# A change to a kernel

A Trainium2 kernel in raw Bass for eight cores. Each change is traced through the code before it is run; then its result is given, and at the end why.

## The inputs

From the reference program:

~~~python
kernel_name = 'mk_xattn_seq_d2_seqx_r8_3f70e7'
~~~

The reference program's inputs, by name, type and shape, before any split over the cores:

~~~text
x: float32 [32, 64, 256]
ctx_1024: float32 [32, 64, 128]
pos_1xS: int32 [1, 64]
mask_BxS_ik0: int32 [32, 64]
L0_xattn_W_mem: float32 [256, 128]
L0_xattn_W_gate: float32 [256, 512]
L0_xattn_b_gate: float32 [256]
L0_xattn_norm_w: float32 [256]
L1_xattn_ln_in_w: float32 [256]
L1_xattn_ln_post_attn_w: float32 [256]
L1_xattn_ln_post_cross_w: float32 [256]
L1_xattn_v_qkv: float32 [256, 768]
L1_xattn_l_qkv: float32 [256, 768]
L1_xattn_v_dense: float32 [256, 256]
L1_xattn_l_dense: float32 [256, 256]
L1_xattn_cq_w: float32 [256, 128]
L1_xattn_ckv_w: float32 [128, 256]
L1_xattn_cdense_w: float32 [128, 256]
L1_xattn_v_gate: float32 [256, 688]
L1_xattn_v_up: float32 [256, 688]
L1_xattn_v_down: float32 [688, 256]
L1_xattn_l_gate: float32 [256, 688]
L1_xattn_l_up: float32 [256, 688]
L1_xattn_l_down: float32 [688, 256]
~~~

## The kernel

This version passes the check below. Parts that the changes do not touch are left out, as marked.

~~~python
from contextlib import ExitStack
import concourse.bass as bass
from concourse import mybir
F32 = mybir.dt.float32
F32R = mybir.dt.float32r
I32 = mybir.dt.int32
ALU = mybir.AluOpType
ACT = mybir.ActivationFunctionType
AX_X = mybir.AxisListType.X
P = 128
B, S, D, C = 32, 64, 256, 128
CORES = 8
TOK = B * S // CORES
NT = TOK // P
KD = D // P
E = 2
HEADS = 16
HD, CHD = D // HEADS, C // HEADS
PAIRS = HEADS // 2
INNER = 688
FULL = INNER // P
LEFT = INNER - FULL * P
UNITS = FULL + 1
WIDE = 2 * P
PARTS = tuple(min(WIDE, INNER - at) for at in range(0, INNER, WIDE))
EPS = 1e-6
MASKED = -1e30
VB, CVB = 2 * HD + 2, 2 * CHD + 2
GU = 2 * INNER
QKV = 3 * D
STAGE = 8 * P
RING = 5
EPS_COL = D
AT_LN = P + S + 8
AT_TRIG = AT_LN + 3 * KD
AT_POS = AT_TRIG + 2 * HD
AT_MASK = AT_POS + S
FIXED = AT_MASK + 2 * NT
def build_program(nc, a, out):
    with ExitStack() as ctx:
        def sb(name, shape, dt=F32):
            return ctx.enter_context(nc.sbuf_tensor(name, shape, dt))
        def sem(name):
            return ctx.enter_context(nc.semaphore(name))
        def sems(name, n):
            return [sem(f"{name}{k}") for k in range(n)]
        qkv_hi, qkv_lo = sb("qkv_hi", [P, KD, E, QKV], F32R), sb("qkv_lo", [P, KD, E, QKV], F32R)
        gu_hi, gu_lo = sb("gu_hi", [P, KD * E * GU], F32R), sb("gu_lo", [P, KD * E * GU], F32R)
# ... lines 49 to 53 left out
        with (nc.sbuf_tensor("xw", [P, KD * C + KD * TOK], F32) as xw,
              nc.sbuf_tensor("cx", [P, TOK + 2 * C], F32) as cx,
              nc.sbuf_tensor("w_l0", [P, KD * D + 2 * D], F32) as w_l0,
              nc.sbuf_tensor("q0", [P, TOK], F32) as q0,
              nc.sbuf_tensor("p0", [P, 2, P], F32) as p0,
              nc.sbuf_tensor("am", [P, TOK], F32) as am,
              nc.sbuf_tensor("xn", [P, NT * D + D], F32) as xn):
            pass
        h = sb("h", [P, NT, INNER])
        h_hi, h_lo = sb("h_hi", [P, UNITS, TOK], F32R), sb("h_lo", [P, UNITS, TOK], F32R)
        t_hi, t_lo = sb("t_hi", [P, KD, E, TOK], F32R), sb("t_lo", [P, KD, E, TOK], F32R)
        f = sb("f", [P, NT, D + 1])
        res = sb("res", [P, NT, D + 1])
        sm = sb("sm", [P, NT, 2, 512])
        v_tok = sb("v_tok", [P, NT, D])
        q_t = sb("q_t", [P, NT, 2, P])
        kblk = sb("kblk", [P, NT, 2, 2, P])
        vblk = sb("vblk", [P, NT, 2, PAIRS, VB])
# ... lines 72 to 76 left out
        x2_t = sb("x2_t", [P, NT, KD, P])
        cq_t = sb("cq_t", [P, NT, P])
        cctx_n = sb("cctx_n", [P, NT, C])
        cctx_t = sb("cctx_t", [P, NT, P])
# ... lines 81 to 84 left out
        ln = fixed[:, AT_LN:AT_LN + 3 * KD].rearrange("p (n k) -> p n k", n=3)
        trig_tab = fixed[0:S, AT_TRIG:AT_TRIG + 2 * HD]
        pos_i = fixed[0:S, AT_POS:AT_POS + S].bitcast(I32)
        mask_in = fixed[:, AT_MASK:AT_MASK + 2 * NT].bitcast(I32).rearrange("p (n t) -> p n t", n=2)
        ident_r, causal_r = sb("ident_r", [P, P], F32R), sb("causal_r", [P, S], F32R)
        qkv_scale = sb("qkv_scale", [P, KD])
        b_row, ones_row = sb("b_row", [1, D]), sb("ones_row", [1, P])
        mask_is1, pick, pick_half = sb("mask_is1", [P, 2, NT]), sb("pick", [P, E, NT]), sb("pick_half", [P, E, NT])
        pos_f, pos_neg = sb("pos_f", [S, S]), sb("pos_neg", [S, S])
        onehot = sb("onehot", [S, 2, S])
        trig, trig_s = sb("trig", [P, 2, HD]), sb("trig_s", [P, NT, 2, HD])
        top0, sum0 = sb("top0", [P, NT]), sb("sum0", [P, 2, NT])
        top = sb("top", [P, NT, 2, 8])
        inv = sb("inv", [P, NT, PAIRS, 2])
        mean_sq, rms = sb("mean_sq", [P, 4, NT]), sb("rms", [P, 4, NT])
        both, minus_half = sb("both", [P, NT]), sb("minus_half", [P, 1])
        idle = sb("idle", [P, 2 * P], F32R)
        ps = ctx.enter_context(nc.psum_tensor("ps", [P, 8, 512], F32))
# ... lines 103 to 110 left out
        w_cdense, ln_mlp = w_late[:, at_cdense:at_cdense + D], w_late[:, at_cdense + D:]
        def SC(t, c):
            return 4 * t + c
        def G(t):
            return 4 * t + 2
        def H(t):
            return 4 * t + 3
        def part_bank(t, j):
            return (SC(t, 0), SC(t, 1), G(t))[j]
        def turned_bank(t, j):
            return (H(t), SC(t, 0), SC(t, 1))[j]
        SC0, P0T, GM, TRIG, Q0 = SC(0, 0), SC(0, 1), SC(1, 0), SC(1, 1), H(1)
        CK, CV = SC(0, 0), SC(0, 1)
        def tile(t):
            return slice(t * P, (t + 1) * P)
        def inner(n):
            return slice(0, P if n < FULL else LEFT)
        def blocks_of(j):
            return range(2 * j, 2 * j + (2 if j < len(PARTS) - 1 else UNITS - 2 * j))
        def gu_part(w, j, k, e):
            width = 2 * PARTS[j]
            at = KD * E * 2 * WIDE * j + (k * E + e) * width
            return w[:, at:at + width]
        chunks = [(a["w_qkv"][k, e], P, QKV, qkv_hi[:, k, e], qkv_lo[:, k, e]) for k in range(KD) for e in range(E)]
        DENSE_CHUNK = len(chunks)
        chunks += [(a["w_dense"], P, KD * E * D, dense_hi[:, :, :].rearrange("p k n -> p (k n)"),
                    dense_lo[:, :, :].rearrange("p k n -> p (k n)"))]
        GU_CHUNK = len(chunks)
# ... lines 139 to 143 left out
        DOWN_CHUNK = len(chunks)
# ... lines 145 to 149 left out
        def turn(n):
            return n // RING + 1
        def h_part(t, j):
            return h[:, t, j * WIDE:j * WIDE + PARTS[j]]
        def part_count(t, j):
            return t * len(PARTS) + j + 1
        def turned_parts(t, j):
            bank = ps[:, turned_bank(t, j), 0:2 * P].rearrange("p (n c) -> p n c", c=P)
            n = 2 * j
            if j < len(PARTS) - 1:
                return [(h_hi[:, n:n + 2, tile(t)], h_lo[:, n:n + 2, tile(t)], bank)]
            return [(h_hi[:, n, tile(t)], h_lo[:, n, tile(t)], bank[:, 0]),
                    (h_hi[0:LEFT, n + 1, tile(t)], h_lo[0:LEFT, n + 1, tile(t)], bank[0:LEFT, 1])]
        def down_chunk(n):
            return DOWN_CHUNK + (n // 2 if n < FULL else (FULL + 1) // 2)
        xw_in, cx_in, gxf_in, gate_m_in, b_in, xn_in, late_in = (
            sem(n) for n in "xw_in cx_in gxf_in gate_m_in b_in xn_in late_in".split())
        stored = sem("stored")
        raw_in, w_hi_r, w_lo_r = (sems(n, RING) for n in "raw_in w_hi_r w_lo_r".split())
        zeroed, filled, scale_r, cq_w_r = sem("zeroed"), sem("filled"), sem("scale_r"), sem("cq_w_r")
        pos_done, trig_mm, trig_r, gm_mm, gm_r = (sem(n) for n in "pos_done trig_mm trig_r gm_mm gm_r".split())
        mask_set, is1, pick_v, picks, half_r, diag_r = (
            sem(n) for n in "mask_set is1 pick_v picks half_r diag_r".split())
        ck_mm, ck_r, cv_r = sem("ck_mm"), sem("ck_r"), sem("cv_r")
        idle_set = sem("idle_set")
        q0_mm, q0_r, sc0_mm, top0_r, low0_r, exp0_r, sum0_r, inv0_r, p0_r = (
            sem(n) for n in "q0_mm q0_r sc0_mm top0_r low0_r exp0_r sum0_r inv0_r p0_r".split())
        p0t_mm, p0t_r, am_mm, am_r, mcz_mm, tanh_r, gated, fused, g_r = (
            sem(n) for n in "p0t_mm p0t_r am_mm am_r mcz_mm tanh_r gated fused g_r".split())
        sq_r, vsum_r, rms_r, x1_r = sems("sq_r", 4), sem("vsum_r"), sems("rms_r", 4), sem("x1_r")
        ft_mm, ft_hi, ft_lo, qk_mm, v_mm, v_r, vb_r = (
            sem(n) for n in "ft_mm ft_hi ft_lo qk_mm v_mm v_r vb_r".split())
        trigs_r, rope_parts, q_rope, k_rope, qt_mm, kt_mm, qt_r, kb_r = (
            sem(n) for n in "trigs_r rope_parts q_rope k_rope qt_mm kt_mm qt_r kb_r".split())
        strip_mm = sems("strip_mm", 2)
        s_mm, top_r, low_r, exp_r, pt_mm, pt_r = (sems(n, 2) for n in "s_mm top_r low_r exp_r pt_mm pt_r".split())
        pv_mm, inv_r, ctx_r = sems("pv_mm", 2), sems("inv_r", 2), sems("ctx_r", 2)
        ctxt_mm, ctx_hi_r, ctx_lo_r, dense_mm, x2_v, x2_r = (
            sem(n) for n in "ctxt_mm ctx_hi_r ctx_lo_r dense_mm x2_v x2_r".split())
        x2t_mm, x2t_r, cq_mm, cq_r = sem("x2t_mm"), sem("x2t_r"), sem("cq_mm"), sem("cq_r")
        cctxt_mm, cctxt_r, cd_mm, x3_r = sem("cctxt_mm"), sem("cctxt_r"), sem("cd_mm"), sem("x3_r")
        mi_r, mi_hi_r, mi_lo_r, mit_hi_mm, mit_lo_mm, mit_hi_r, mit_lo_r = (
            sem(n) for n in "mi_r mi_hi_r mi_lo_r mit_hi_mm mit_lo_mm mit_hi_r mit_lo_r".split())
        gu_mm, ht_mm, th_r, tg_r, h_r, h_hi_r, h_lo_r, down_mm, y_v, y_r = (
            sem(n) for n in "gu_mm ht_mm th_r tg_r h_r h_hi_r h_lo_r down_mm y_v y_r".split())
        def f32(ap):
            return ap.bitcast(F32)
        block = ctx.enter_context(nc.Block())
        @block.sync
        def _(sp):
            def load_chunk(n):
                src, rows, cols = chunks[n][:3]
                if n >= RING:
                    sp.wait_ge(w_lo_r[n % RING], turn(n - RING))
                sp.dma_start(stage[0:rows, n % RING, 0:cols], src).then_inc(raw_in[n % RING], 16)
            sp.dma_start(xw[:, :], a["xw"]).then_inc(xw_in, 16)
            sp.dma_start(cx[:, :], a["cx"]).then_inc(cx_in, 16)
            sp.dma_start(gxf[:, :], a["gxf"]).then_inc(gxf_in, 16)
            sp.dma_start(w_l0[:, 0:KD * D + D], a["w_gate_m"]).then_inc(gate_m_in, 16)
            sp.dma_start(b_row[:, :], a["b_gate"]).then_inc(b_in, 16)
            load_chunk(0)
            load_chunk(1)
# ... lines 212 to 222 left out
        def _(act):
            def copy(out_, in_, scale=1.0):
                return act.activation(out_, in_, ACT.Copy, scale=scale)
            def split_chunk(n):
                _, rows, cols, hi, _ = chunks[n]
                act.wait_ge(raw_in[n % RING], 16 * turn(n))
                copy(hi, stage[0:rows, n % RING, 0:cols]).then_inc(w_hi_r[n % RING], 1)
            def squares(n, t):
                return (sm[:, t, 0, :], sm[:, t, 1, :], kblk[:, t].rearrange("p m e n -> p (m e n)"),
                        vblk[:, t].rearrange("p b h c -> p (b h c)"))[n]
            def mean_square(n, t, x, width):
                act.activation(squares(n, t)[:, 0:width], x[:, t, 0:width],
                               ACT.Square, scale=float(D) ** -0.5,
                               accum_out=mean_sq[:, n, t:t + 1]).then_inc(sq_r[n], 1)
            def ck_blocks():
                act.wait_ge(ck_mm, 1)
                for m in range(4):
                    last = copy(ckblk[:, m, :], ps[:, CK, 0:TOK], consts[:, 2 + m:3 + m])
                last.then_inc(ck_r, 1)
            def q0_out():
                act.wait_ge(q0_mm, 1)
                copy(q0[:, :], ps[:, Q0, 0:TOK], float(D) ** -0.5).then_inc(q0_r, 1)
            def exp0():
                act.wait_ge(low0_r, 1)
                act.activation(p0[:, 0, :], p0[:, 0, :], ACT.Exp).then_inc(exp0_r, 1)
            def gm_out():
                act.wait_ge(gm_mm, 1)
                copy(w_ctx[:, D:2 * D], ps[:, GM, 0:D]).then_inc(gm_r, 1)
            def p0_t_out():
                act.wait_ge(p0t_mm, 1)
                copy(p0[:, 1, :], ps[:, P0T, 0:P]).then_inc(p0t_r, 1)
            def am_out(t):
                act.wait_ge(am_mm, t + 1)
                copy(am[:, tile(t)], ps[:, H(t), 0:P]).then_inc(am_r, 1)
            def trig_out():
                act.wait_ge(trig_mm, 1)
                copy(trig[:, :, :], ps[:, TRIG, 0:2 * HD]).then_inc(trig_r, 1)
            def mask_tables():
                act.wait_ge(gxf_in, 16)
                copy(ident_r[:, :], ident)
                copy(causal_r[:, :], causal).then_inc(mask_set, 1)
            def diagonals(t):
                act.wait_ge(picks, 1)
                for e in range(E):
                    last = copy(diag[:, t, e, :], ident, pick[:, e, t:t + 1])
                last.then_inc(diag_r, 1)
            def gate(t):
                act.wait_ge(mcz_mm, t + 1)
                act.activation(f[:, t, 0:D], ps[:, G(t), D:2 * D], ACT.Tanh, scale=0.5).then_inc(tanh_r, 1)
            def squares_f(t):
                act.wait_ge(fused, t + 1)
                mean_square(0, t, f, D + 1)
            def squares_g(t):
                act.wait_ge(g_r, t + 1)
                mean_square(1, t, res, D)
            def split_ft(t):
                act.wait_ge(ft_mm, t + 1)
                act.wait_ge(scale_r, 1)
                for k in range(KD):
                    copy(t_hi[:, k, :, tile(t)], ps[:, H(t), k * E * P:(k + 1) * E * P].rearrange("p (e n) -> p e n", e=E),
                         qkv_scale[:, k:k + 1]).then_inc(ft_hi, 1)
            def trig_scale(t):
                act.wait_ge(rms_r[1], t + 1)
                if t == 0:
                    act.wait_ge(trig_r, 1)
                copy(trig_s[:, t], trig[:, :, :], rms[:, 1, t:t + 1]).then_inc(trigs_r, 1)
            def residual(t):
                act.wait_ge(rms_r[0], t + 1)
                copy(res[:, t, 0:D], res[:, t, 0:D], rms[:, 0, t:t + 1]).then_inc(x1_r, 1)
            def values_out(t):
                act.wait_ge(v_mm, t + 1)
                act.wait_ge(rms_r[1], t + 1)
                copy(v_tok[:, t, :], ps[:, H(t), 0:D], rms[:, 1, t:t + 1]).then_inc(v_r, 1)
            def fill_vblk(t):
                act.wait_ge(v_r, t + 1)
                v = v_tok[:, t, :].rearrange("p (h e c) -> p h e c", h=PAIRS, e=2)
                for b in range(2):
                    for e in range(2):
                        last = copy(vblk[64 * e:64 * e + 64, t, b, :, e * HD:(e + 1) * HD], v[64 * b:64 * b + 64, :, e, :])
                last.then_inc(vb_r, 1)
            def q_out(t):
                act.wait_ge(qt_mm, t + 1)
                copy(q_t[:, t, :, :], ps[:, G(t), 0:2 * P]).then_inc(qt_r, 1)
            def probs(t, k, c):
                act.wait_ge(low_r[k], 2 * t + c + 1)
                if k == 1:
                    act.wait_ge(rms_r[2], t + 1)
                x = sm[:, t, c, :]
                act.activation(x, x, ACT.Exp, scale=float(HD) ** -0.5 if k == 0 else rms[:, 2, t:t + 1]
                               ).then_inc(exp_r[k], 1)
            def probs_t_out(t, k, c):
                act.wait_ge(pt_mm[k], 2 * t + c + 1)
                copy(sm[:, t, c, :], ps[:, SC(t, c), :]).then_inc(pt_r[k], 1)
            def ctx_t_out(t):
                act.wait_ge(ctxt_mm, t + 1)
                copy(ctx_hi[:, t], ps[:, G(t), 0:D].rearrange("p (k n) -> p k n", k=KD)).then_inc(ctx_hi_r, 1)
            def squares_x2(t):
                act.wait_ge(x2_r, t + 1)
                mean_square(2, t, res, D + 1)
            def x2_t_out(t):
                act.wait_ge(x2t_mm, t + 1)
                copy(x2_t[:, t], ps[:, G(t), 0:D]).then_inc(x2t_r, 1)
            def cq_out(t):
                act.wait_ge(cq_mm, t + 1)
                copy(cq_t[:, t, :], ps[:, G(t), 2 * P:3 * P], float(CHD) ** -0.5).then_inc(cq_r, 1)
            def cctx_t_out(t):
                act.wait_ge(cctxt_mm, t + 1)
                copy(cctx_t[:, t, :], ps[:, G(t), 3 * P:4 * P]).then_inc(cctxt_r, 1)
            def squares_x3(t):
                act.wait_ge(x3_r, t + 1)
                mean_square(3, t, res, D + 1)
            def mi_high(t):
                act.wait_ge(mi_r, t + 1)
                act.wait_ge(rms_r[3], t + 1)
                copy(mi_hi[:, t, :], f[:, t, 0:D], rms[:, 3, t:t + 1]).then_inc(mi_hi_r, 1)
            def mi_high_out(t):
                act.wait_ge(mit_hi_mm, t + 1)
                copy(t_hi[:, :, :, tile(t)], ps[:, G(t), :].rearrange("p (k e n) -> p k e n", k=KD, e=E)
                     ).then_inc(mit_hi_r, 1)
            def tanh_part(t, j):
                act.wait_ge(gu_mm, part_count(t, j))
                act.activation(h_part(t, j), ps[:, part_bank(t, j), 0:PARTS[j]], ACT.Tanh, scale=0.5).then_inc(th_r, 1)
            def split_h(t, j):
                act.wait_ge(ht_mm, part_count(t, j))
                for hi, _, turned in turned_parts(t, j):
                    last = copy(hi, turned)
                last.then_inc(h_hi_r, 1)
            act.preload_act_table(ACT.Exp)
            q0_out()
            exp0()
            diagonals(0)
            diagonals(1)
            gm_out()
            p0_t_out()
            am_out(0)
            am_out(1)
# ... lines 359 to 437 left out
        def _(dve):
            def split_hi(n):
                _, rows, cols, hi, _ = chunks[n]
                dve.wait_ge(raw_in[n % RING], 16 * turn(n))
                dve.tensor_copy(hi, stage[0:rows, n % RING, 0:cols]).then_inc(w_hi_r[n % RING], 1)
            def split_lo(n):
                _, rows, cols, hi, lo = chunks[n]
                dve.wait_ge(w_hi_r[n % RING], turn(n))
                dve.tensor_tensor(lo, stage[0:rows, n % RING, 0:cols], f32(hi), ALU.subtract).then_inc(w_lo_r[n % RING], 1)
            def lo_part(out_, full, hi_part):
                return dve.tensor_tensor(out_, full, f32(hi_part), ALU.subtract)
            def weighted_sum(out_, in0, factor, in1):
                return dve.scalar_tensor_tensor(out=out_, in0=in0, scalar=factor, in1=in1, op0=ALU.mult, op1=ALU.add)
            def idle_zeros():
                dve.memset(f32(idle[:, :]), 0.0).then_inc(idle_set, 1)
            def fixed_columns():
                for x in (f, res):
                    dve.memset(x[:, :, EPS_COL:EPS_COL + 1], (EPS * D) ** 0.5)
                dve.memset(ones_row[:, :], 1.0).then_inc(zeroed, 1)
            def ones_in_blocks():
                dve.wait_ge(zeroed, 2)
                for e in range(2):
                    dve.memset(vblk[64 * e:64 * e + 64, :, :, :, 2 * HD + e:2 * HD + e + 1], 1.0)
                    last = dve.memset(cvblk[64 * e:64 * e + 64, :, :, :, 2 * CHD + e:2 * CHD + e + 1], 1.0)
                last.then_inc(filled, 1)
            def softmax0_and_picks():
                sc0 = ps[:, SC0, 0:P].rearrange("p (t s) -> p t s", s=S)
                p = p0[:, 0, :].rearrange("p (t s) -> p t s", s=S)
                dve.wait_ge(sc0_mm, 1)
                dve.tensor_reduce(top0[:, :], sc0, AX_X, ALU.max).then_inc(top0_r, 1)
                dve.wait_ge(top0_r, 1)
                dve.tensor_tensor(p, sc0, top0[:, :].unsqueeze(2).to_broadcast([P, NT, S]),
                                  ALU.subtract).then_inc(low0_r, 1)
                dve.wait_ge(gxf_in, 16)
                dve.tensor_scalar(mask_is1[:, :, :], mask_in, 1.0, None, ALU.is_equal).then_inc(is1, 1)
                dve.wait_ge(is1, 1)
                dve.scalar_tensor_tensor(out=pick[:, 0, :], in0=mask_is1[:, 0, :], scalar=consts[:, 6:7],
                                         in1=mask_is1[:, 1, :], op0=ALU.mult, op1=ALU.mult).then_inc(pick_v, 1)
                dve.wait_ge(exp0_r, 1)
                dve.tensor_reduce(sum0[:, 0, :], p, AX_X, ALU.add).then_inc(sum0_r, 1)
                dve.wait_ge(pick_v, 1)
                dve.tensor_scalar(pick[:, 1, :], pick[:, 0, :], -1.0, 1.0, ALU.mult, ALU.add).then_inc(picks, 1)
                dve.wait_ge(sum0_r, 1)
                dve.reciprocal(sum0[:, 1, :], sum0[:, 0, :]).then_inc(inv0_r, 1)
                dve.wait_ge(picks, 1)
                dve.tensor_scalar(pick_half[:, :, :], pick[:, :, :], 0.5, None, ALU.mult).then_inc(half_r, 1)
                dve.wait_ge(inv0_r, 1)
                dve.tensor_tensor(p, p, sum0[:, 1, :].unsqueeze(2).to_broadcast([P, NT, S]), ALU.mult).then_inc(p0_r, 1)
            def positions():
                dve.wait_ge(gxf_in, 16)
                dve.tensor_copy(pos_f[:, :], pos_i).then_inc(pos_done, 1)
                dve.wait_ge(pos_done, 1)
                dve.tensor_scalar(pos_neg[:, :], pos_f[:, :], 0.0, float(S), ALU.is_lt, ALU.mult).then_inc(pos_done, 1)
                dve.wait_ge(pos_done, 2)
                dve.tensor_tensor(pos_f[:, :], pos_f[:, :], pos_neg[:, :], ALU.add).then_inc(pos_done, 1)
                dve.wait_ge(pos_done, 3)
                dve.tensor_scalar(pos_f[:, :], pos_f[:, :], 0.0, float(S - 1), ALU.max, ALU.min).then_inc(pos_done, 1)
                dve.wait_ge(pos_done, 4)
                dve.tensor_scalar(onehot[:, :, :], pos_f[:, :].unsqueeze(1).to_broadcast([S, 2, S]),
                                  consts[0:S, 7:8], None, ALU.is_equal).then_inc(pos_done, 1)
            def fuse(t):
# ... lines 499 to 505 left out
            def weigh(t):
                dve.wait_ge(fused, t + 1)
                dve.wait_ge(xn_in, 16)
                dve.tensor_tensor(res[:, t, 0:D], f[:, t, 0:D], norm0, ALU.mult).then_inc(g_r, 1)
            def split_ft(t):
                dve.wait_ge(ft_hi, KD * (t + 1))
                for k in range(KD):
                    dve.scalar_tensor_tensor(
                        out=t_lo[:, k, :, tile(t)], in0=ps[:, H(t), k * E * P:(k + 1) * E * P].rearrange("p (e n) -> p e n", e=E),
                        scalar=qkv_scale[:, k:k + 1], in1=f32(t_hi[:, k, :, tile(t)]), op0=ALU.mult, op1=ALU.subtract
                    ).then_inc(ft_lo, 1)
            def rotary(t, part):
                dve.wait_ge(trigs_r, t + 1)
                dve.wait_ge(qk_mm, t + 1)
                cols = slice(part * D, (part + 1) * D)
                ra, rb, qk = sm[:, t, 0, cols], ps[:, SC(t, part), 0:D], ps[:, G(t), cols]
                dve.tensor_tensor(ra.rearrange("p (h c) -> p h c", c=HD), qk.rearrange("p (h c) -> p h c", c=HD),
                                  trig_s[:, t, 0, :].unsqueeze(1).to_broadcast([P, HEADS, HD]), ALU.mult)
                q, r = (x.rearrange("p (h e c) -> p h e c", h=HEADS, e=2) for x in (qk, rb))
                for e in range(2):
                    sin = trig_s[:, t, 1, e * HD // 2:(e + 1) * HD // 2]
                    last = dve.tensor_tensor(r[:, :, e, :], q[:, :, 1 - e, :],
                                             sin.unsqueeze(1).to_broadcast([P, HEADS, HD // 2]), ALU.mult)
                last.then_inc(rope_parts, 1)
                dve.wait_ge(rope_parts, 2 * t + (1 if part else 2))
                dve.tensor_tensor(ra, ra, rb, ALU.add).then_inc(k_rope if part else q_rope, 1)
            def k_out(t):
                dve.wait_ge(kt_mm, t + 1)
                k = ps[:, H(t), D:2 * D].rearrange("p (m n) -> p m n", m=2)
                dve.tensor_tensor(kblk[:, t], k.unsqueeze(2).to_broadcast([P, 2, 2, P]),
                                  consts[:, 0:2].unsqueeze(1).unsqueeze(3).to_broadcast([P, 2, 2, P]), ALU.mult).then_inc(kb_r, 1)
            def less_top(t, k, c):
                src = ps[:, SC(t, c), :].rearrange("p (g s) -> p g s", s=S)
                to = sm[:, t, c, :].rearrange("p (g s) -> p g s", s=S)
                highest = top[:, t, c, :]
                dve.wait_ge(s_mm[k], 2 * t + c + 1)
                dve.tensor_reduce(highest, src, AX_X, ALU.max).then_inc(top_r[k], 1)
                dve.wait_ge(top_r[k], 2 * t + c + 1)
                dve.tensor_tensor(to, src, highest.unsqueeze(2).to_broadcast([P, 8, S]),
                                  ALU.subtract).then_inc(low_r[k], 1)
            def context(t, k):
                width, block_, to = ((HD, VB, ctx_n), (CHD, CVB, cctx_n))[k]
                dve.wait_ge(pv_mm[k], t + 1)
                pv = ps[:, H(t), 0:PAIRS * block_].rearrange("p (h c) -> p h c", c=block_)
                dve.reciprocal(inv[:, t, :, :], pv[:, :, 2 * width:block_]).then_inc(inv_r[k], 1)
                dve.wait_ge(inv_r[k], t + 1)
                to = to[:, t, :].rearrange("p (h e c) -> p h e c", h=PAIRS, e=2)
                for e in range(2):
                    last = dve.tensor_tensor(to[:, :, e, :], pv[:, :, e * width:(e + 1) * width],
                                             inv[:, t, :, e:e + 1].to_broadcast([P, PAIRS, width]), ALU.mult)
                last.then_inc(ctx_r[k], 1)
            def cv_blocks():
# ... lines 558 to 564 left out
            def ctx_t_low(t):
                dve.wait_ge(ctx_hi_r, t + 1)
                lo_part(ctx_lo[:, t], ps[:, G(t), 0:D].rearrange("p (k n) -> p k n", k=KD), ctx_hi[:, t]).then_inc(ctx_lo_r, 1)
            def add_dense(t):
                dve.wait_ge(x1_r, t + 1)
# ... lines 570 to 574 left out
            def x3_weigh(t):
                dve.wait_ge(x3_r, t + 1)
                dve.wait_ge(late_in, 16)
                dve.tensor_tensor(f[:, t, 0:D], res[:, t, 0:D], ln_mlp, ALU.mult).then_inc(mi_r, 1)
            def add_cross(t):
                dve.wait_ge(cd_mm, t + 1)
                dve.tensor_tensor(res[:, t, 0:D], ps[:, H(t), 0:D], res[:, t, 0:D], ALU.add).then_inc(x3_r, 1)
            def mi_low(t):
                dve.wait_ge(mi_hi_r, t + 1)
                dve.scalar_tensor_tensor(out=mi_lo[:, t, :], in0=f[:, t, 0:D], scalar=rms[:, 3, t:t + 1],
                                         in1=f32(mi_hi[:, t, :]), op0=ALU.mult, op1=ALU.subtract).then_inc(mi_lo_r, 1)
            def mi_low_out(t):
                dve.wait_ge(mit_lo_mm, t + 1)
                dve.tensor_copy(t_lo[:, :, :, tile(t)], ps[:, H(t), :].rearrange("p (k e n) -> p k e n", k=KD, e=E)
                                ).then_inc(mit_lo_r, 1)
# ... lines 590 to 596 left out
            def h_low(t, j):
                dve.wait_ge(h_hi_r, part_count(t, j))
                for hi, lo, turned in turned_parts(t, j):
                    last = lo_part(lo, turned, hi)
                last.then_inc(h_lo_r, 1)
            def result(t):
# ... lines 603 to 609 left out
                    dve.wait_ge(down_mm, t + 2)
                weighted_sum(y[:, t, :], second, pick_half[:, 1, t:t + 1], res[:, t, 0:D]).then_inc(y_r, 1)
            idle_zeros()
            fixed_columns()
            ones_in_blocks()
            softmax0_and_picks()
            positions()
            split_hi(0)
            split_lo(0)
            split_lo(1)
            fuse(0)
            weigh(0)
            fuse(1)
# ... lines 623 to 674 left out
        def _(pool):
            def split_lo(n):
                _, rows, cols, hi, lo = chunks[n]
                pool.wait_ge(w_hi_r[n % RING], turn(n))
                pool.tensor_tensor(lo, stage[0:rows, n % RING, 0:cols], f32(hi), ALU.subtract).then_inc(w_lo_r[n % RING], 1)
            def root(n, t):
                pool.wait_ge(sq_r[n], t + 1)
                pool.tensor_tensor(rms[:, n, t:t + 1], mean_sq[:, n, t:t + 1], minus_half[:, :], ALU.pow
                                   ).then_inc(rms_r[n], 1)
# ... lines 684 to 691 left out
            def zero_blocks():
                pool.memset(minus_half[:, :], -0.5)
                pool.memset(vblk[:, :, :, :, :], 0.0)
                pool.memset(cvblk[:, :, :, :, :], 0.0).then_inc(zeroed, 1)
            def qkv_scales():
                pool.wait_ge(gxf_in, 16)
                pool.tensor_tensor(qkv_scale[:, :], ln[:, 0, :], ln[:, 2, :], ALU.mult).then_inc(scale_r, 1)
            def cross_q_weights():
                pool.wait_ge(late_in, 16)
                for k in range(KD):
                    last = pool.tensor_tensor(w_cq[:, k * C:(k + 1) * C], w_cq[:, k * C:(k + 1) * C],
                                              ln[:, 1, k:k + 1].to_broadcast([P, C]), ALU.mult)
                last.then_inc(cq_w_r, 1)
# ... lines 705 to 727 left out
        def _(pe):
            def mm(o, lhs, rhs, start=True, stop=True):
                return pe.matmul(o, lhs, rhs, start=start, stop=stop, skip_group_check=True)
            def product(o, lh, ll, rh, rl, start=False, stop=False):
                mm(o, lh, rh, start, False)
                mm(o, lh, rl, False, False)
                return mm(o, ll, rh, False, stop)
            def keep_warm(n, bank):
                for _ in range(n):
                    mm(ps[:, bank, 0:2 * P], idle[:, 0:P], idle[:, :])
            def idle_product(bank):
                mm(ps[:, bank, 0:2 * P], idle[:, 0:P], idle[:, :])
            def warm_start():
                idle_product(H(0))
            def warm_gate():
                idle_product(P0T)
            def warm_scores(t):
                pe.wait_ge(qt_r, t + 1)
                idle_product(G(t))
            def warm_dense(t):
                pe.wait_ge(ctx_lo_r, t + 1)
                idle_product(G(t))
            def warm_cross(t):
                pe.wait_ge(x2_r, t + 1)
                idle_product(H(t))
            def warm_probs(t):
                pe.wait_ge(cq_r, t + 1)
                idle_product(G(t))
            def warm_norm():
                pe.wait_ge(pt_r[1], 1)
                idle_product(SC(0, 0))
            def gate_bias(t):
                pe.wait_ge(zeroed, 2)
                pe.wait_ge(b_in, 16)
                mm(ps[:, G(t), D:2 * D], ones_row[:, :], b_row[:, :], False, False)
            def q0_product():
                pe.wait_ge(xw_in, 16)
                for k in range(KD):
                    last = mm(ps[:, Q0, 0:TOK], w_mem[:, k * C:(k + 1) * C], x_t[:, k, :], k == 0, k == KD - 1)
                last.then_inc(q0_mm, 1)
            def gm_product():
                pe.wait_ge(gate_m_in, 16)
                for k in range(KD):
                    last = mm(ps[:, GM, 0:D], w_mem[:, k * C:(k + 1) * C], w_gate_m[:, k * D:(k + 1) * D], k == 0, k == KD - 1)
                last.then_inc(gm_mm, 1)
            def trig_product():
                pe.wait_ge(pos_done, 5)
                mm(ps[:, TRIG, 0:2 * HD], onehot[:, :, :], trig_tab).then_inc(trig_mm, 1)
            def gate_x(t, k):
                pe.wait_ge(gxf_in, 16)
                z = ps[:, G(t), D:2 * D]
                mm(z, x_t[:, k, tile(t)], w_gate_x[:, k * D:(k + 1) * D], k == 0, False)
            def scores0():
                pe.wait_ge(q0_r, 1)
# ... lines 782 to 787 left out
            def probs0_t():
                pe.wait_ge(p0_r, 1)
                pe.transpose(ps[:, P0T, 0:P], p0[:, 0, :], ident).then_inc(p0t_mm, 1)
# ... lines 791 to 797 left out
            def context_gate(t):
                pe.wait_ge(gm_r, 1)
                pe.wait_ge(am_r, t + 1)
                mm(ps[:, G(t), :], am[:, tile(t)], w_ctx, False, True).then_inc(mcz_mm, 1)
            def ctx_kv():
                pe.wait_ge(late_in, 16)
# ... lines 804 to 808 left out
            def fused_t(t):
                pe.wait_ge(fused, t + 1)
                pe.wait_ge(diag_r, t + 1)
                for k in range(KD):
                    last = mm(ps[:, H(t), k * E * P:(k + 1) * E * P], f[:, t, k * P:(k + 1) * P], f32(diag[:, t]))
                last.then_inc(ft_mm, 1)
            def qkv_high(t, k):
                pe.wait_ge(ft_hi, KD * t + k + 1)
                for e in range(E):
                    pe.wait_ge(w_lo_r[(k * E + e) % RING], turn(k * E + e))
                    mm(ps[:, G(t), :], t_hi[:, k, e, tile(t)], qkv_hi[:, k, e, 0:2 * D], k + e == 0, False)
                    mm(ps[:, G(t), :], t_hi[:, k, e, tile(t)], qkv_lo[:, k, e, 0:2 * D], False, False)
            def qkv_low(t):
                for k in range(KD):
                    pe.wait_ge(ft_lo, KD * t + k + 1)
                    for e in range(E):
                        last = mm(ps[:, G(t), :], t_lo[:, k, e, tile(t)], qkv_hi[:, k, e, 0:2 * D], False, k + e == KD + E - 2)
                last.then_inc(qk_mm, 1)
            def qkv_values(t):
# ... lines 828 to 833 left out
                last.then_inc(v_mm, 1)
            def mask(t, idle_products=0):
                if t == 0:
                    pe.wait_ge(mask_set, 1)
                    pe.wait_ge(am_r, 1)
                keep_warm(idle_products, SC(t, 0))
                for c in range(2):
                    mm(ps[:, SC(t, c), :], ident_r[:, :], causal_r[:, :].unsqueeze(1).to_broadcast([P, 8, S]), True, False)
            def keys_t(t, idle_products=0):
                pe.wait_ge(v_r, t + 1)
                keep_warm(idle_products, H(t))
                pe.wait_ge(k_rope, t + 1)
                for i in range(2, 4):
                    last = pe.transpose(ps[:, H(t), i * P:(i + 1) * P], sm[:, t, 0, i * P:(i + 1) * P], ident)
                last.then_inc(kt_mm, 1)
            def queries_t(t):
                pe.wait_ge(q_rope, t + 1)
                for i in range(2):
                    last = pe.transpose(ps[:, G(t), i * P:(i + 1) * P], sm[:, t, 0, i * P:(i + 1) * P], ident)
                last.then_inc(qt_mm, 1)
            def scores(t):
                pe.wait_ge(qt_r, t + 1)
                pe.wait_ge(kb_r, t + 1)
                for j in range(4):
                    if j >= 2:
                        pe.wait_ge(strip_mm[0], 2 * t + j - 1)
                    for m in range(2):
                        for b in range(2):
                            r, s = slice(32 * j, 32 * j + 32), slice(b * S, (b + 1) * S)
                            at = j // 2 * 2 * P + m * P
                            last = mm(ps[64 * b:64 * b + 64, SC(t, j % 2), at:at + P], q_t[r, t, m, s],
                                      kblk[r, t, m, :, s], False, True)
                    last.then_inc((strip_mm, s_mm)[j // 2][0], 1)
            def cross_scores(t):
                pe.wait_ge(cq_r, t + 1)
                pe.wait_ge(ck_r, 1)
                pe.wait_ge(cv_r, 1)
                for j in range(4):
                    if j >= 2:
                        pe.wait_ge(strip_mm[1], 2 * t + j - 1)
                    for b in range(2):
                        r, s = slice(32 * j, 32 * j + 32), slice(b * S, (b + 1) * S)
                        last = mm(ps[64 * b:64 * b + 64, SC(t, j % 2), j // 2 * 2 * P:(j // 2 + 1) * 2 * P], cq_t[r, t, s],
                                  ckblk[r, :, t * P + b * S:t * P + (b + 1) * S])
                    last.then_inc((strip_mm, s_mm)[j // 2][1], 1)
            def probs_t(t, k, c):
                pe.wait_ge(exp_r[k], 2 * t + c + 1)
                for i in range(4):
                    last = pe.transpose(ps[:, SC(t, c), i * P:(i + 1) * P], sm[:, t, c, i * P:(i + 1) * P], ident)
                last.then_inc(pt_mm[k], 1)
            def values(t, k, c):
                pe.wait_ge(pt_r[k], 2 * t + c + 1)
                if k == 0 and c == 0:
                    pe.wait_ge(filled, 1)
                    pe.wait_ge(vb_r, t + 1)
                blocks, width = ((vblk, VB), (cvblk, CVB))[k]
                for h in range(PAIRS):
                    j, m = (h % 4, h // 4) if k == 0 else (h // 2, h % 2)
                    if j % 2 != c:
                        continue
                    at = j // 2 * 2 * P + m * P
                    for b in range(2):
                        last = mm(ps[64 * b:64 * b + 64, H(t), h * width:(h + 1) * width],
                                  sm[:, t, j % 2, at + b * S:at + (b + 1) * S], blocks[:, t, b, h, :])
                if c == 1:
                    last.then_inc(pv_mm[k], 1)
            def context_t(t):
                pe.wait_ge(ctx_r[0], t + 1)
                for k in range(KD):
                    last = pe.transpose(ps[:, G(t), k * P:(k + 1) * P], ctx_n[:, t, k * P:(k + 1) * P], ident)
                last.then_inc(ctxt_mm, 1)
            def dense(t):
                pe.wait_ge(w_lo_r[DENSE_CHUNK % RING], turn(DENSE_CHUNK))
                pe.wait_ge(ctx_hi_r, t + 1)
                for k in range(KD):
                    mm(ps[:, H(t), :], ctx_hi[:, t, k, :], dense_hi[:, k, :], k == 0, False)
                    mm(ps[:, H(t), :], ctx_hi[:, t, k, :], dense_lo[:, k, :], False, False)
                pe.wait_ge(ctx_lo_r, t + 1)
                for k in range(KD):
                    last = mm(ps[:, H(t), :], ctx_lo[:, t, k, :], dense_hi[:, k, :], False, k == KD - 1)
                last.then_inc(dense_mm, 1)
            def cross_input_t(t):
                pe.wait_ge(x2_r, t + 1)
                for k in range(KD):
                    last = pe.transpose(ps[:, G(t), k * P:(k + 1) * P], res[:, t, k * P:(k + 1) * P], ident)
                last.then_inc(x2t_mm, 1)
            def cross_q(t):
                pe.wait_ge(x2t_r, t + 1)
                pe.wait_ge(cq_w_r, 1)
                for k in range(KD):
                    last = mm(ps[:, G(t), 2 * P:3 * P], w_cq[:, k * C:(k + 1) * C], x2_t[:, t, k, :], k == 0, k == KD - 1)
                last.then_inc(cq_mm, 1)
            def cross_context_t(t):
                pe.wait_ge(ctx_r[1], t + 1)
                pe.transpose(ps[:, G(t), 3 * P:4 * P], cctx_n[:, t, :], ident).then_inc(cctxt_mm, 1)
            def cross_dense(t):
                pe.wait_ge(cctxt_r, t + 1)
                mm(ps[:, H(t), 0:D], cctx_t[:, t, :], w_cdense).then_inc(cd_mm, 1)
            def mlp_input_t(t):
                pe.wait_ge(mi_hi_r, t + 1)
                for k in range(KD):
                    last = mm(ps[:, G(t), k * E * P:(k + 1) * E * P], mi_hi[:, t, k * P:(k + 1) * P], diag[:, t])
                last.then_inc(mit_hi_mm, 1)
                pe.wait_ge(mi_lo_r, t + 1)
                pe.wait_ge(x3_r, t + 1)
                for k in range(KD):
                    last = mm(ps[:, H(t), k * E * P:(k + 1) * E * P], mi_lo[:, t, k * P:(k + 1) * P], diag[:, t])
                last.then_inc(mit_lo_mm, 1)
# ... lines 942 to 962 left out
            def down(t):
                parts = [(H(t), slice(0, E * D))] if t < NT - 1 else [(H(t), slice(0, D)), (G(t), slice(D, E * D))]
                for bank, cols in parts:
# ... lines 966 to 973 left out
                    last.then_inc(down_mm, 1)
            pe.wait_ge(idle_set, 1)
            keep_warm(12, H(0))
            q0_product()
# ... lines 978 to 1047 left out
            warm_dense(0)
            cross_input_t(0)
            warm_scores(1)
            warm_scores(1)
# ... lines 1052 to 1056 left out
            warm_scores(1)
            warm_scores(1)
            warm_scores(1)
            context_t(1)
            cross_q(0)
            dense(1)
            cross_scores(0)
            cross_input_t(1)
            cross_q(1)
            cross_scores(1)
            probs_t(0, 1, 0)
            probs_t(0, 1, 1)
            warm_cross(0)
            warm_cross(0)
            warm_cross(0)
            warm_cross(0)
            warm_cross(0)
            warm_cross(0)
            warm_cross(0)
            warm_cross(0)
            warm_cross(0)
            warm_cross(0)
            values(0, 1, 0)
            values(0, 1, 1)
            probs_t(1, 1, 0)
            warm_probs(0)
            warm_probs(0)
            warm_probs(0)
            warm_probs(0)
            warm_probs(0)
            warm_probs(0)
            cross_context_t(0)
            probs_t(1, 1, 1)
            cross_dense(0)
            warm_cross(1)
            warm_cross(1)
            warm_cross(1)
            warm_cross(1)
            warm_cross(1)
            warm_cross(1)
            warm_cross(1)
            warm_cross(1)
            warm_cross(1)
            warm_cross(1)
            values(1, 1, 0)
            values(1, 1, 1)
            mlp_input_t(0)
            warm_probs(1)
            warm_probs(1)
            warm_probs(1)
# ... lines 1107 to 1134 left out
def kernel(**inputs):
# ... lines 1136 to 1139 left out
    def by_k(w):
        return w.reshape(-1, P, w.shape[1]).transpose(1, 0, 2).reshape(P, -1)
# ... lines 1142 to 1197 left out
    a = {n: nc.dram_tensor(f"in_{n}", x.shape, mybir.dt.from_np(x.dtype), kind="ExternalInput").ap()
         for n, x in {**shared, **per_core[0]}.items()}
    out = nc.dram_tensor("out_y", (NT, P, D), F32, kind="ExternalOutput").ap()
# ... lines 1201 to 1205 left out
~~~

## The check

Each version is built for the chip and then run in the instruction-level simulator with its race detector on. The run must end, and the outputs must be finite and agree with the reference within bounds. A version can fail by a data race, a semaphore race, a deadlock, NaN or inf, wrong values, a read of memory that it has not written, or a refusal by the build. The simulator fills memory that was never written with NaN and refuses most reads of bytes that still belong to an earlier tile. The race detector takes semaphore waits and drains, with what follows from them, as order. Queue order serves between TensorE's matmuls and transposes, except in the row-tile case below; on another engine it does not order a compute instruction's write after an earlier compute instruction's read, whatever the distance. It also counts as data races, when nothing orders them, two engines on one PSUM bank and 32-partition quadrant, reads included; two matmuls from different row tiles of one tiling mode into one bank and quadrant; and two Pool instructions in which different Q7 cores both read or both write the same 16 partitions, the cores being counted from each operand's start partition. A wait on an engine's compute instruction covers its earlier compute instructions. Most reads of SBUF or PSUM bytes last written under another tensor's name are refused, padding included.

## Change 1, to the kernel above

~~~diff
--- before.py
+++ after.py
@@ -57,6 +57,9 @@
               nc.sbuf_tensor("q0", [P, TOK], F32) as q0,
               nc.sbuf_tensor("p0", [P, 2, P], F32) as p0,
               nc.sbuf_tensor("am", [P, TOK], F32) as am,
+              nc.sbuf_tensor("b_row", [1, D], F32) as b_row,
+              nc.sbuf_tensor("b_hi", [1, D], F32R) as b_hi,
+              nc.sbuf_tensor("b_lo", [1, D], F32R) as b_lo,
               nc.sbuf_tensor("xn", [P, NT * D + D], F32) as xn):
             pass
         h = sb("h", [P, NT, INNER])
@@ -88,7 +91,7 @@
         mask_in = fixed[:, AT_MASK:AT_MASK + 2 * NT].bitcast(I32).rearrange("p (n t) -> p n t", n=2)
         ident_r, causal_r = sb("ident_r", [P, P], F32R), sb("causal_r", [P, S], F32R)
         qkv_scale = sb("qkv_scale", [P, KD])
-        b_row, ones_row = sb("b_row", [1, D]), sb("ones_row", [1, P])
+        ones_row = sb("ones_row", [1, P], F32R)
         mask_is1, pick, pick_half = sb("mask_is1", [P, 2, NT]), sb("pick", [P, E, NT]), sb("pick_half", [P, E, NT])
         pos_f, pos_neg = sb("pos_f", [S, S]), sb("pos_neg", [S, S])
         onehot = sb("onehot", [S, 2, S])
@@ -115,6 +118,10 @@
             return 4 * t + 2
         def H(t):
             return 4 * t + 3
+        def strip_bank(t, j):
+            return (SC(t, 0), SC(t, 1), G(t), H(t))[j]
+        def half_banks(t, c):
+            return ps[:, strip_bank(t, 2 * c):strip_bank(t, 2 * c) + 2, 0:2 * P]
         def part_bank(t, j):
             return (SC(t, 0), SC(t, 1), G(t))[j]
         def turned_bank(t, j):
@@ -171,7 +178,7 @@
         mask_set, is1, pick_v, picks, half_r, diag_r = (
             sem(n) for n in "mask_set is1 pick_v picks half_r diag_r".split())
         ck_mm, ck_r, cv_r = sem("ck_mm"), sem("ck_r"), sem("cv_r")
-        idle_set = sem("idle_set")
+        idle_set, b_hi_r, b_lo_r = sem("idle_set"), sem("b_hi_r"), sem("b_lo_r")
         q0_mm, q0_r, sc0_mm, top0_r, low0_r, exp0_r, sum0_r, inv0_r, p0_r = (
             sem(n) for n in "q0_mm q0_r sc0_mm top0_r low0_r exp0_r sum0_r inv0_r p0_r".split())
         p0t_mm, p0t_r, am_mm, am_r, mcz_mm, tanh_r, gated, fused, g_r = (
@@ -181,7 +188,6 @@
             sem(n) for n in "ft_mm ft_hi ft_lo qk_mm v_mm v_r vb_r".split())
         trigs_r, rope_parts, q_rope, k_rope, qt_mm, kt_mm, qt_r, kb_r = (
             sem(n) for n in "trigs_r rope_parts q_rope k_rope qt_mm kt_mm qt_r kb_r".split())
-        strip_mm = sems("strip_mm", 2)
         s_mm, top_r, low_r, exp_r, pt_mm, pt_r = (sems(n, 2) for n in "s_mm top_r low_r exp_r pt_mm pt_r".split())
         pv_mm, inv_r, ctx_r = sems("pv_mm", 2), sems("inv_r", 2), sems("ctx_r", 2)
         ctxt_mm, ctx_hi_r, ctx_lo_r, dense_mm, x2_v, x2_r = (
@@ -242,6 +248,9 @@
             def q0_out():
                 act.wait_ge(q0_mm, 1)
                 copy(q0[:, :], ps[:, Q0, 0:TOK], float(D) ** -0.5).then_inc(q0_r, 1)
+            def bias_high():
+                act.wait_ge(b_in, 16)
+                copy(b_hi[:, :], b_row[:, :]).then_inc(b_hi_r, 1)
             def exp0():
                 act.wait_ge(low0_r, 1)
                 act.activation(p0[:, 0, :], p0[:, 0, :], ACT.Exp).then_inc(exp0_r, 1)
@@ -349,6 +358,7 @@
                 last.then_inc(h_hi_r, 1)
             act.preload_act_table(ACT.Exp)
             q0_out()
+            bias_high()
             exp0()
             diagonals(0)
             diagonals(1)
@@ -453,7 +463,7 @@
             def fixed_columns():
                 for x in (f, res):
                     dve.memset(x[:, :, EPS_COL:EPS_COL + 1], (EPS * D) ** 0.5)
-                dve.memset(ones_row[:, :], 1.0).then_inc(zeroed, 1)
+                dve.memset(f32(ones_row[:, :]), 1.0).then_inc(zeroed, 1)
             def ones_in_blocks():
                 dve.wait_ge(zeroed, 2)
                 for e in range(2):
@@ -483,6 +493,9 @@
                 dve.tensor_scalar(pick_half[:, :, :], pick[:, :, :], 0.5, None, ALU.mult).then_inc(half_r, 1)
                 dve.wait_ge(inv0_r, 1)
                 dve.tensor_tensor(p, p, sum0[:, 1, :].unsqueeze(2).to_broadcast([P, NT, S]), ALU.mult).then_inc(p0_r, 1)
+            def bias_low():
+                dve.wait_ge(b_hi_r, 1)
+                lo_part(b_lo[:, :], b_row[:, :], b_hi[:, :]).then_inc(b_lo_r, 1)
             def positions():
                 dve.wait_ge(gxf_in, 16)
                 dve.tensor_copy(pos_f[:, :], pos_i).then_inc(pos_done, 1)
@@ -535,13 +548,13 @@
                 dve.tensor_tensor(kblk[:, t], k.unsqueeze(2).to_broadcast([P, 2, 2, P]),
                                   consts[:, 0:2].unsqueeze(1).unsqueeze(3).to_broadcast([P, 2, 2, P]), ALU.mult).then_inc(kb_r, 1)
             def less_top(t, k, c):
-                src = ps[:, SC(t, c), :].rearrange("p (g s) -> p g s", s=S)
-                to = sm[:, t, c, :].rearrange("p (g s) -> p g s", s=S)
-                highest = top[:, t, c, :]
+                src = half_banks(t, c).rearrange("p j (g s) -> p j g s", s=S)
+                to = sm[:, t, c, :].rearrange("p (j g s) -> p j g s", j=2, s=S)
+                highest = top[:, t, c, :].rearrange("p (j g) -> p j g", j=2)
                 dve.wait_ge(s_mm[k], 2 * t + c + 1)
                 dve.tensor_reduce(highest, src, AX_X, ALU.max).then_inc(top_r[k], 1)
                 dve.wait_ge(top_r[k], 2 * t + c + 1)
-                dve.tensor_tensor(to, src, highest.unsqueeze(2).to_broadcast([P, 8, S]),
+                dve.tensor_tensor(to, src, highest.unsqueeze(3).to_broadcast([P, 2, 4, S]),
                                   ALU.subtract).then_inc(low_r[k], 1)
             def context(t, k):
                 width, block_, to = ((HD, VB, ctx_n), (CHD, CVB, cctx_n))[k]
@@ -613,6 +626,7 @@
             fixed_columns()
             ones_in_blocks()
             softmax0_and_picks()
+            bias_low()
             positions()
             split_hi(0)
             split_lo(0)
@@ -742,7 +756,7 @@
             def warm_gate():
                 idle_product(P0T)
             def warm_scores(t):
-                pe.wait_ge(qt_r, t + 1)
+                pe.wait_ge(low_r[0], 2 * t + 2)
                 idle_product(G(t))
             def warm_dense(t):
                 pe.wait_ge(ctx_lo_r, t + 1)
@@ -751,15 +765,16 @@
                 pe.wait_ge(x2_r, t + 1)
                 idle_product(H(t))
             def warm_probs(t):
-                pe.wait_ge(cq_r, t + 1)
+                pe.wait_ge(low_r[1], 2 * t + 2)
                 idle_product(G(t))
             def warm_norm():
                 pe.wait_ge(pt_r[1], 1)
                 idle_product(SC(0, 0))
             def gate_bias(t):
                 pe.wait_ge(zeroed, 2)
-                pe.wait_ge(b_in, 16)
-                mm(ps[:, G(t), D:2 * D], ones_row[:, :], b_row[:, :], False, False)
+                pe.wait_ge(b_lo_r, 1)
+                for part in (b_hi, b_lo):
+                    mm(ps[:, G(t), D:2 * D], ones_row[:, :], part[:, :], False, False)
             def q0_product():
                 pe.wait_ge(xw_in, 16)
                 for k in range(KD):
@@ -837,8 +852,11 @@
                     pe.wait_ge(mask_set, 1)
                     pe.wait_ge(am_r, 1)
                 keep_warm(idle_products, SC(t, 0))
-                for c in range(2):
-                    mm(ps[:, SC(t, c), :], ident_r[:, :], causal_r[:, :].unsqueeze(1).to_broadcast([P, 8, S]), True, False)
+                causal_rows(t, 0)
+            def causal_rows(t, c):
+                for j in range(2 * c, 2 * c + 2):
+                    mm(ps[:, strip_bank(t, j), 0:2 * P], ident_r[:, :],
+                       causal_r[:, :].unsqueeze(1).to_broadcast([P, 4, S]), True, False)
             def keys_t(t, idle_products=0):
                 pe.wait_ge(v_r, t + 1)
                 keep_warm(idle_products, H(t))
@@ -854,28 +872,26 @@
             def scores(t):
                 pe.wait_ge(qt_r, t + 1)
                 pe.wait_ge(kb_r, t + 1)
-                for j in range(4):
-                    if j >= 2:
-                        pe.wait_ge(strip_mm[0], 2 * t + j - 1)
-                    for m in range(2):
+                causal_rows(t, 1)
+                for m in range(2):
+                    for j in range(4):
                         for b in range(2):
                             r, s = slice(32 * j, 32 * j + 32), slice(b * S, (b + 1) * S)
-                            at = j // 2 * 2 * P + m * P
-                            last = mm(ps[64 * b:64 * b + 64, SC(t, j % 2), at:at + P], q_t[r, t, m, s],
+                            last = mm(ps[64 * b:64 * b + 64, strip_bank(t, j), m * P:(m + 1) * P], q_t[r, t, m, s],
                                       kblk[r, t, m, :, s], False, True)
-                    last.then_inc((strip_mm, s_mm)[j // 2][0], 1)
+                        if m == 1 and j % 2 == 1:
+                            last.then_inc(s_mm[0], 1)
             def cross_scores(t):
                 pe.wait_ge(cq_r, t + 1)
                 pe.wait_ge(ck_r, 1)
                 pe.wait_ge(cv_r, 1)
                 for j in range(4):
-                    if j >= 2:
-                        pe.wait_ge(strip_mm[1], 2 * t + j - 1)
                     for b in range(2):
                         r, s = slice(32 * j, 32 * j + 32), slice(b * S, (b + 1) * S)
-                        last = mm(ps[64 * b:64 * b + 64, SC(t, j % 2), j // 2 * 2 * P:(j // 2 + 1) * 2 * P], cq_t[r, t, s],
+                        last = mm(ps[64 * b:64 * b + 64, strip_bank(t, j), 0:2 * P], cq_t[r, t, s],
                                   ckblk[r, :, t * P + b * S:t * P + (b + 1) * S])
-                    last.then_inc((strip_mm, s_mm)[j // 2][1], 1)
+                    if j % 2 == 1:
+                        last.then_inc(s_mm[1], 1)
             def probs_t(t, k, c):
                 pe.wait_ge(exp_r[k], 2 * t + c + 1)
                 for i in range(4):
@@ -883,18 +899,20 @@
                 last.then_inc(pt_mm[k], 1)
             def values(t, k, c):
                 pe.wait_ge(pt_r[k], 2 * t + c + 1)
+                if c == 0:
+                    pe.wait_ge(low_r[k], 2 * t + 2)
                 if k == 0 and c == 0:
                     pe.wait_ge(filled, 1)
                     pe.wait_ge(vb_r, t + 1)
                 blocks, width = ((vblk, VB), (cvblk, CVB))[k]
                 for h in range(PAIRS):
                     j, m = (h % 4, h // 4) if k == 0 else (h // 2, h % 2)
-                    if j % 2 != c:
+                    if j // 2 != c:
                         continue
-                    at = j // 2 * 2 * P + m * P
+                    at = j % 2 * 2 * P + m * P
                     for b in range(2):
                         last = mm(ps[64 * b:64 * b + 64, H(t), h * width:(h + 1) * width],
-                                  sm[:, t, j % 2, at + b * S:at + (b + 1) * S], blocks[:, t, b, h, :])
+                                  sm[:, t, c, at + b * S:at + (b + 1) * S], blocks[:, t, b, h, :])
                 if c == 1:
                     last.then_inc(pv_mm[k], 1)
             def context_t(t):
@@ -1060,12 +1078,6 @@
             context_t(1)
             cross_q(0)
             dense(1)
-            cross_scores(0)
-            cross_input_t(1)
-            cross_q(1)
-            cross_scores(1)
-            probs_t(0, 1, 0)
-            probs_t(0, 1, 1)
             warm_cross(0)
             warm_cross(0)
             warm_cross(0)
@@ -1076,6 +1088,22 @@
             warm_cross(0)
             warm_cross(0)
             warm_cross(0)
+            cross_scores(0)
+            cross_input_t(1)
+            cross_q(1)
+            warm_cross(1)
+            warm_cross(1)
+            warm_cross(1)
+            warm_cross(1)
+            warm_cross(1)
+            warm_cross(1)
+            warm_cross(1)
+            warm_cross(1)
+            warm_cross(1)
+            warm_cross(1)
+            cross_scores(1)
+            probs_t(0, 1, 0)
+            probs_t(0, 1, 1)
             values(0, 1, 0)
             values(0, 1, 1)
             probs_t(1, 1, 0)
@@ -1088,16 +1116,6 @@
             cross_context_t(0)
             probs_t(1, 1, 1)
             cross_dense(0)
-            warm_cross(1)
-            warm_cross(1)
-            warm_cross(1)
-            warm_cross(1)
-            warm_cross(1)
-            warm_cross(1)
-            warm_cross(1)
-            warm_cross(1)
-            warm_cross(1)
-            warm_cross(1)
             values(1, 1, 0)
             values(1, 1, 1)
             mlp_input_t(0)
~~~

### Trace

1. Hunks in order.
   - Scoped block: `b_row`, `b_hi`, `b_lo`, each [1, D], enter before `xn`. The old `b_row` goes and `ones_row` becomes F32R.
   - `strip_bank` and `half_banks` are new: strips 0 to 3 lie in SC0, SC1, G, H.
   - `b_hi_r` and `b_lo_r` are added; `strip_mm` is removed.
   - ACT gets `bias_high`. DVE gets `bias_low` after `softmax0_and_picks`, and its memset of `ones_row` goes through `f32`.
   - `less_top` reads two banks.
   - `warm_scores` and `warm_probs` wait on `low_r`.
   - `gate_bias` does two F32R products.
   - `mask`, `scores`, `cross_scores` and `values` are regrouped.
   - Warm calls move around `cross_scores`.

2. Scores, t=0. `causal_rows(0, 0)` writes SC0 and SC1 columns 0:256. `causal_rows(0, 1)` writes G and H with start=True, which clears bits over the bank and sets those of columns 0:256. Then m=0, j=0..3 go to banks 0, 1, 2, 3, and m=1 goes to the same banks at columns 128:256. Do two row tiles meet in one bank? Row tile 32j only ever writes `strip_bank(t, j)`, so each bank sees one row tile. The removed `strip_mm` waits guarded two row tiles sharing a bank, and no such pair remains. The products accumulate onto set bits. `s_mm[0]` is raised at m=1, j=1 and j=3, giving 2 per t; matmuls complete in program order, so each increment covers its half.

3. Are G and H free when scores start? G holds q and k. Q's transposes in G are read by `q_out`, which raises `qt_r`. K is read by rotary part 1, then `k_rope`, `kt_mm`, `k_out`, `kb_r`. Scores wait for both `qt_r` and `kb_r`. H columns 0:D are read by `values_out`, which raises `v_r`, waited in `keys_t`; H columns D:2D are read by `k_out`. All of these readers precede the writes.

4. `less_top`: c=0 gives banks 0 and 1, c=1 gives banks 2 and 3. The source is [P, 2, 4, 64], `highest` is [P, 2, 4], and broadcasting gives [P, 2, 4, 64]. The destination has 512 columns as 2x4x64. One PSUM tensor input feeds the subtraction. `probs_t(t, k, 0)` transposes into SC0 after `exp_r` 1, and that follows `low_r` 1, whose read covered SC0 and SC1. These shapes and orders hold.

5. `values`: strip j lies in `sm[:, t, j // 2]` at `j % 2 * 256 + m * 128`. H=5, k=0 gives j=1, m=1, c=0, at=384. For k=1, h=7 gives j=3, m=1, c=1, at=384. Cross strip j occupies 256 columns, head pairs 2j and 2j+1, so the mapping agrees. H is written by `values`, and c=0 waits for `low_r[k] >= 2t+2`, which follows the DVE read of H.

6. Cross part. `cross_scores(0)` writes G and H. G's last reader is `cq_out`, and `cq_r` is waited. H's dense sum is read before `x2_r`, to which `cross_input_t(0)` and the moved `warm_cross(0)` wait. `warm_cross(1)` now stands before `cross_scores(1)`, so it cannot destroy strip 3. `warm_probs(0)` waits for `low_r[1] >= 2`; `cross_scores(0)` was issued earlier. The printed `warm_scores(1)` calls stand just before `context_t(1)`. Their wait for `low_r[0] >= 4` needs `scores(1)` issued earlier, in the part left out.

7. Bias. `bias_high` waits for `b_in` and writes F32R; `bias_low` waits for `b_hi_r` and subtracts. `ones_row` gets 1.0 through a bitcast, as `idle` does. Hi plus lo restores the bias up to rounding. Could it deadlock? `bias_low` stands after `softmax0_and_picks`, which waits for `sc0_mm`. Thus `gate_bias` must follow `scores0` on the PE queue. Their positions are in left-out lines. ACT order `q0_out, bias_high, exp0` has no cycle.

8. Space and aliasing. The scoped tensors share their base with `h` and what follows it. NT=2, KD=2, TOK=256, INNER=688, UNITS=6. In floats per partition: `xw` 0:768, `cx` 768:1280, `w_l0` 1280:2304, `q0` 2304:2560, `p0` 2560:2816, `am` 2816:3072. A [1, D] tensor still takes its bytes on all partitions, so `b_row` is 3072:3328, `b_hi` 3328:3584, `b_lo` 3584:3840. `xn` moves from 3072:3840 to 3840:4608.

9. What lies on top? `h` is 0:1376, `h_hi` 1376:2912, `h_lo` 2912:4448, `t_hi` 4448:5472. Formerly `xn` ended at 3840, inside `h_lo`, which is first written in the MLP. Now `xn[608:768]` shares floats 4448:4608 with the start of `t_hi`. The three bias tensors themselves lie in `h_lo` and are dead by then.

10. Who writes those bytes early? ACT `split_ft(0)`: `copy(t_hi[:, k, :, tile(0)], ...)` with k=0, e=0 covers floats 4448:4576. Its waits are `ft_mm >= 1` and `scale_r`. `ft_mm` comes from `fused_t(0)`, which waits for `fused >= 1` and `diag_r`. Nothing there concerns tile 1.

11. Who reads them? `weigh(t)` waits for `xn_in` and reads `norm0`, a D-wide row. The definition is left out; by size `xn` holds NT*D inputs and D of norm. If norm is last, it is 4352:4608, and columns 96:256 are shared, read by `weigh(0)` and `weigh(1)`. If norm is first, the shared tail is input of tile 1, which only `fuse` could read. Either way a tile 1 read seems to touch these bytes.

12. Is tile 1's read ordered with `split_ft(0)`? DVE order prints `fuse(0), weigh(0), fuse(1)`, so tile 1 is weighed after `fused` reached 1, the only DVE progress `fused_t(0)` needs. An order could only come from ACT passing `squares_g(1)`, which waits for `g_r >= 2`, ahead of `split_ft(0)`; for norm first, `squares_f(1)` would do. That part of the ACT queue is left out. The printed waits supply no such edge, and `split_ft(0)` feeds QKV for tile 0, so holding it for tile 1 would be unusual. The same question stands for `weigh(0)`, which also runs after `fused` is raised.

13. Weighing. Bank regrouping and softmax mapping close. The strongest finding is the 160-float overlap of `xn` with `t_hi`: an ACT write and a DVE read that no printed wait orders. If the read comes first it is a race; if the write came first, the read would also meet another tensor's bytes. A race is the forecast. A cycle through `b_lo_r` is less likely. A pass would need an order from the left-out lines, such as ACT's unseen order placing the tile 1 squares first.

Verdict before the run: it fails with a data race (chance of passing: 27 in 100).

### Result

The version failed with a data race.

~~~text
RaceCondition: Single-core race (core 0)
WRITE(t_hi) without proper synchronization with prior op READ(xn) which is DVE instruction #29, but this WRITE is only synchronized with DVE instructions through #28.
Prior Instruction I-347 : DVE TensorTensor wait:S[xn_in]>=16 out=[dt.float32@res_set:[[514, 128], [1, 256]]] in=[dt.float32@f_set:[[514, 128], [1, 256]], dt.float32@xn_set+512:[[768, 128], [1, 256]]] op=AluOpType.mult  update:S[g_r]++1
Current Instruction I-124 : ACT Activation wait:S[scale_r]>=1 out=[dt.float32r@t_hi_set:[[1024, 128], [256, 2], [1, 128]]] in=[dt.float32@ps_set+1536:[[4096, 128], [1, 256]], 0, dt.float32@qkv_scale_set:[[2, 128], [1, 1]], 0] func=ActivationFunctionType.Copy  update:S[ft_hi]++1
~~~

## Trying a fix

Steps 8 to 12 found it: READ(xn) at +512 is `norm0` in `weigh(0)`, DVE #29; `split_ft(0)` on ACT is ordered only through #28. A repair must return `xn` below float 4448 and put only an operand retired before `fused` over `t_hi`: `b_row`.

~~~diff
--- before.py
+++ after.py
@@ -58,8 +58,8 @@
               nc.sbuf_tensor("p0", [P, 2, P], F32) as p0,
               nc.sbuf_tensor("am", [P, TOK], F32) as am,
-              nc.sbuf_tensor("b_row", [1, D], F32) as b_row,
+              nc.sbuf_tensor("xn", [P, NT * D + D], F32) as xn,
               nc.sbuf_tensor("b_hi", [1, D], F32R) as b_hi,
               nc.sbuf_tensor("b_lo", [1, D], F32R) as b_lo,
-              nc.sbuf_tensor("xn", [P, NT * D + D], F32) as xn):
+              nc.sbuf_tensor("b_row", [1, D], F32) as b_row):
             pass
         h = sb("h", [P, NT, INNER])
~~~

`xn` returns to 3072:3840; `b_hi` and `b_lo` end at 4352, inside `h_lo`. `b_row` at 4352:4608 overlaps `t_hi`, but `bias_low` follows `bias_high` and precedes `fuse(0)`, so `fused`, then `ft_mm`, orders both reads before `split_ft(0)`. The space total is unchanged. Left-out early writes of `h_lo`, or a wait on `low_r` in an unprinted warm call, could still fail; a pass is the likelier outcome. Chance of passing: 77 in 100.

The patched version passed the check.

The pass confirms that the overlap of `xn` with `t_hi` was the fault, and the check finds no second one. The patched version was not run on a chip. It cures the fault by placement: no wait is added and no part of the change is lost. "A repair must return `xn` below float 4448" is too strong: with DVE's `weigh(1)` moved ahead of DVE's `split_ft(0)`, a wait before ACT's `split_ft(0)` for `g_r` to reach 2 would order both reads of the norm row, in `weigh(0)` and `weigh(1)`. A count of 1 covers only `weigh(0)`. Such a wait must not stand ahead of ACT work that `fuse(1)` needs, and that part of ACT's queue is left out.

## Why change 1 failed

The deciding rule comes from the check: a wait on an engine's compute instruction covers that instruction and the engine's earlier compute instructions, nothing later. Before the change placement protected the lines: `xn` ended inside `h_lo`, clear of `t_hi`. On a chip the engines run independently, and the Trainium skill's architecture overview calls unsynchronized access to the same memory a real hazard. `split_ft(0)` could overwrite part of the norm row before `weigh(0)` or `weigh(1)` reads it, and the output would then be wrong. How often that would happen before `weigh(0)` reads it is not shown, since the version was not run on a chip.

The trace in hindsight. Steps 8 to 12 decided it. Step 12 is false in "An order could only come from ACT passing `squares_g(1)`": a wait on any later DVE instruction, directly or through PE, would order the read too. Its phrase "the only DVE progress" is inexact as well: `diag_r` also needs DVE's `picks`, but that comes before `fuse(0)` on DVE and orders nothing more. Step 12 also led with tile 1, while the reported pair is `weigh(0)`, which it named last. The offset in the message settles step 11's doubt: the norm row is last in `xn`. The message also settles that no unseen order covered `weigh(0)`. Steps 11 and 12 rested on left-out lines, and so did step 6 on `warm_scores(1)` and step 7 on `gate_bias`. The patched version keeps both of those parts and passes, so no fault that the check finds lay there.

To carry over. When a tensor is added to a scoped block whose space later tensors reuse, add up every offset after it, and check which later tensor each shifted buffer now lies under and what orders the last read before the first write.
